# A change to a kernel

A Trainium2 kernel in raw Bass. Each change is traced through the code before it is run; then its result is given, and at the end why.

## The inputs

The reference program's inputs, by name, type and shape:

~~~text
x: float32 [16, 128, 128]
ctx_1024: float32 [16, 128, 128]
g_xattn: float32 [4]
g_ffn: float32 [4]
L0_xattn_W_proj: float32 [128, 128]
L0_xattn_b_proj: float32 [128]
L0_ffn_Wg: float32 [128, 8]
L0_ffn_W1: float32 [8, 128, 256]
L0_ffn_W2: float32 [8, 128, 256]
L0_ffn_W3: float32 [8, 256, 128]
L1_xattn_gamma_x: float32 [128]
L1_xattn_beta_x: float32 [128]
L1_xattn_gamma_l: float32 [128]
L1_xattn_beta_l: float32 [128]
L1_xattn_Wq: float32 [128, 512]
L1_xattn_Wkv: float32 [128, 1024]
L1_xattn_Wo: float32 [512, 128]
L1_ffn_router_w: float32 [16, 128]
L1_ffn_router_bias: float32 [16]
L1_ffn_up_proj: float32 [16, 128, 64]
L1_ffn_gate_proj: float32 [16, 128, 64]
L1_ffn_down_proj: float32 [16, 64, 128]
L1_ffn_sh_gate: float32 [128, 128]
L1_ffn_sh_up: float32 [128, 128]
L1_ffn_sh_down: float32 [128, 128]
L2_xattn_W_q: float32 [128, 128]
L2_xattn_b_q: float32 [128]
L2_xattn_W_k: float32 [128, 128]
L2_xattn_b_k: float32 [128]
L2_xattn_W_v: float32 [128, 128]
L2_xattn_b_v: float32 [128]
L2_xattn_W_out: float32 [128, 128]
L2_xattn_b_out: float32 [128]
L2_ffn_W_r: float32 [128, 128]
L2_ffn_W_k: float32 [128, 128]
L2_ffn_W_v: float32 [128, 128]
L2_ffn_mu_r: float32 [128]
L2_ffn_mu_k: float32 [128]
L3_xattn_Wq: float32 [128, 128]
L3_xattn_bq: float32 [128]
L3_xattn_Wk: float32 [128, 128]
L3_xattn_bk: float32 [128]
L3_xattn_Wv: float32 [128, 128]
L3_xattn_bv: float32 [128]
L3_xattn_Wo: float32 [128, 128]
L3_xattn_bo: float32 [128]
L3_ffn_Wr: float32 [8, 128]
L3_ffn_W1: float32 [8, 512, 128]
L3_ffn_b1: float32 [8, 512]
L3_ffn_W2: float32 [8, 128, 512]
L3_ffn_b2: float32 [8, 128]
~~~

## The kernel

This version passes the check below. Parts that the changes do not touch are left out, as marked.

~~~python
import concourse.bass as bass
from concourse import mybir
from contextlib import ExitStack
import numpy as np
FP32 = mybir.dt.float32
BF16 = mybir.dt.bfloat16
FP32R = mybir.dt.float32r
U32 = mybir.dt.uint32
I32 = mybir.dt.int32
ALU = mybir.AluOpType
ACT = mybir.ActivationFunctionType
AX = mybir.AxisListType
B, T, D = 16, 128, 128
# ... lines 14 to 19 left out
INNER = L1H * L1D
# ... lines 21 to 26 left out
SHARE = B * T
REGIONS = (E0 + 1, E1 + 1)
# ... lines 29 to 47 left out
    at, out = 0, {}
# ... lines 49 to 52 left out
def split(ap, b):
    return ap.rearrange("p (a b) -> p a b", b=b)
# ... lines 55 to 57 left out
def at(tile, b):
    if isinstance(b, int):
        return tile[:, b, :]
    return tile[:, bass.ds(b, 1), :].rearrange("p o n -> p (o n)")
def wait(eng, sem, value):
    if not isinstance(value, int) or value > 0:
        eng.wait_ge(sem, value)
# ... lines 65 to 68 left out
def walk(eng, stages):
    lags = [lag for _, lag in stages]
    for t in range(min(lags), max(lags) + B):
        for stage, lag in stages:
            if 0 <= t - lag < B:
                stage(t - lag, (t - lag) % 2)
# ... lines 75 to 82 left out
        self.nc, self.core, self.held, self.following, self.cleared = nc, core, [], [], False
    def new(self, prefix, text, following=False):
        made = [self.nc.alloc_semaphore(f"{prefix}_{name}") for name in text.split()]
        if following:
            self.following += made
        else:
            self.held += made
        return made
# ... lines 91 to 100 left out
        self.cleared = True
# ... lines 102 to 105 left out
def set_up(nc, ctx, k, a):
    def sb(name, shape, dt=FP32):
        return ctx.enter_context(nc.sbuf_tensor(name, shape, dt))
    k.x = sb("x_tok", [T, B, D])
    k.ctx = sb("ctx_tok", [T, B, D])
    k.ctxT = sb("ctx_feat", [D, B, T])
    k.xT = sb("xhat_feat", [D, B, T])
    k.rows_t = sb("rows", [128, width(ROWS)])
    k.rows = views(k.rows_t, ROWS)
    k.cols_t = sb("cols", [128, width(COLS)])
    k.cols = views(k.cols_t, COLS)
# ... lines 117 to 145 left out
    k.omu = sb("one_minus_mu", [128, 2])
# ... lines 147 to 152 left out
    k.to = sb("block_to", [T, RING], U32)
    k.small = sb("small", [128, 256])
    k.bank = ctx.enter_context(nc.psum_tensor("banks", [128, 8, 512], FP32))
def scratch(nc, ctx, k):
    k.e, k.pT, k.work, k.mid = (ctx.enter_context(nc.sbuf_tensor(name, shape, FP32)) for name, shape in (
# ... lines 158 to 172 left out
    t.past = p[0:n_experts, 0:t.blocks]
    t.over_limit = p[0:n_experts, 64:64 + SHARE // T]
    t.need, t.coef = p[0:n_experts, 96:97], p[0:n_experts, 97:98]
    t.mix = split(p[:, 128:128 + 3 * B], B)
# ... lines 177 to 276 left out
def load_block(nc, sems, k, a, ld):
    s = Semaphores()
    (s.zeroed, s.tanh, s.transposed, s.ctxT, s.ready, s.empty, s.order) = sems.new("load", """
        zeroed tanh transposed ctxT ready empty order""")
    c, rows = k.c, k.rows
    with nc.Block() as block:
# ... lines 283 to 303 left out
        def _(pe):
            pe.wait_ge(ld.consts, 16)
            pe.wait_ge(ld.rows, 32)
            for b in range(B):
                if b % 4 == 0:
                    pe.wait_ge(ld.ctx[b // 4], 16)
                last = nc.tensor.transpose(k.bank[:, b // 4, (b % 4) * T:(b % 4 + 1) * T], k.ctx[:, b, :], c["ident"])
# ... lines 311 to 346 left out
def small_head_attention(nc, sems, k, tag, src, masked, project, w_out, tg, tgb, w_gate, n_gate, ld, a, following=None):
# ... lines 348 to 350 left out
     s.ctxs, s.qkv, s.max, s.recip, s.biased, s.padded, s.kept) = sems.new(tag, """
        q keys shifted scores ots added logits_out xs2 otr exp pT ptr o oTp xh2 xT2 xh kT v xTp vpad pv
        oT out logits xhT ctxs qkv max recip biased padded kept""")
    c, cols = k.c, k.cols
    bank = k.bank
    MA, MB, PT = 6, 7, 4
    w = k.work
    qT = split(w[:, 0:256], T)
    kx = w[:, 1024:2048].rearrange("p (s j t) -> p s j t", s=2, j=HG)
    vpad = w[:, 2048:3072].rearrange("p (s h c) -> p s h c", s=2, h=NH)
    xh = split(w[:, 3072:3328], D)
    xhT = split(w[:, 3328:3584], T)
    kT = split(w[:, 3584:3840], T)
    ctxs = split(w[:, 3840:4096], T)
# ... lines 365 to 375 left out
    if w_gate is not None:
        routing_names(sems, tag, s)
        choose, place, rank, begin, count, mark, send = routing_steps(nc, k, s, ld, n_gate, 0)
# ... lines 379 to 384 left out
    with nc.Block() as block:
        @block.sync
        def _(sp):
            sems.clear_last(sp)
            if not project:
                half = SHARE // 128 * LINE // 2
                for part, region in enumerate([k.regions[0]] * REGIONS[0] + [k.regions[1]] * REGIONS[1]):
# ... lines 392 to 396 left out
                    from_ = (part if part <= E0 else part - REGIONS[0]) * SHARE
# ... lines 398 to 412 left out
        def _(pe):
            def scores(first):
                def stage(b, sl):
# ... lines 416 to 421 left out
                    for g in range(first, first + 2):
                        rows_ = slice(32 * g, 32 * g + 32)
                        last = nc.tensor.matmul(bank[:, g, :], qT[rows_, sl, :],
# ... lines 425 to 428 left out
            def output_transpose(b, sl):
# ... lines 430 to 434 left out
                for g in range(NG):
                    last = nc.tensor.transpose(bank[:, MB, g * 128:(g + 1) * 128], ots[:, g * 128:(g + 1) * 128],
                                               c["ident"])
                last.then_inc(s.otr, 1)
            def probs(first):
                def stage(b, sl):
                    wait(pe, s.exp, b + 1)
                    for g in range(first, first + 2):
# ... lines 443 to 445 left out
                        for j in range(HG):
                            h = g * HG + j
                            last = nc.tensor.transpose(bank[:, PT + g % 2, j * T:(j + 1) * T],
# ... lines 449 to 464 left out
            def in_T(b, sl):
# ... lines 466 to 473 left out
            def pv(b, sl):
                wait(pe, s.pT, b * NG + NG)
                wait(pe, s.vpad, b + 1)
                for g in range(NG):
                    for j in range(HG):
                        h = g * HG + j
                        last = nc.tensor.matmul(bank[32 * j:32 * j + 32, PT, g * T:(g + 1) * T], vpad[:, sl, h, :],
# ... lines 481 to 489 left out
            def qkv(b, sl):
# ... lines 491 to 504 left out
        def _(dve):
# ... lines 506 to 535 left out
            def stats_in(b, sl):
# ... lines 537 to 541 left out
            def norm_in(b, sl):
# ... lines 543 to 554 left out
            def values(b, sl):
# ... lines 556 to 566 left out
        def _(pool):
            pool.wait_ge(s.padded, 2)
            def dev_in(b, sl):
# ... lines 570 to 608 left out
        def _(act):
# ... lines 610 to 626 left out
            def in_T(b, sl):
# ... lines 628 to 656 left out
def latent_attention(nc, sems, k, ld, following):
# ... lines 658 to 660 left out
     s.logits, s.inv, s.max, s.nmax, s.xh, s.kept) = sems.new("a1", """
        ch lh v inT q k_ctx k_lat exp scores k1 kvT k2 t1 k3 t2 q1 v1 norm pT oT ptr pv added logits_out
        out xh2 xs2 xT2 logits inv max nmax xh kept""")
    c, cols, bank, w = k.c, k.cols, k.bank, k.work
    MA, MB, PT = 6, 7, 4
    qT = w[:, 0:1024].rearrange("p (s h t) -> p s h t", s=2, h=L1P)
    kT = w[:, 2048:4096].rearrange("p (s h t) -> p s h t", s=2, h=L1P)
# ... lines 668 to 672 left out
    ch, xh, lh, xh2, xs2 = (split(m[:, n * 256:(n + 1) * 256], 128) for n in range(5))
# ... lines 674 to 679 left out
    choose, place, rank, begin, count, mark, send = routing_steps(nc, k, s, ld, E1, 1)
# ... lines 681 to 689 left out
    with nc.Block() as block:
# ... lines 691 to 695 left out
        def _(pe):
            def in_T(b, sl):
# ... lines 698 to 702 left out
            def scores(half):
                def stage(b, sl):
# ... lines 705 to 708 left out
                    for p in range(2 * half, 2 * half + 2):
                        for par in range(2):
                            rows_ = slice(64 * par, 64 * par + 64)
                            last = nc.tensor.matmul(bank[:, 2 * half + par, (p % 2) * 256:(p % 2) * 256 + 256],
# ... lines 713 to 715 left out
            def project(weight, part, done, gate):
                def stage(b, sl):
                    gate(b)
                    for p in range(L1P):
                        last = nc.tensor.matmul(bank[:, MA, p * T:(p + 1) * T], k.w[weight][:, p * 128:(p + 1) * 128],
# ... lines 721 to 727 left out
            def values(i):
# ... lines 729 to 733 left out
            def probs(g0):
                def stage(b, sl):
                    for g in range(g0, g0 + 2):
# ... lines 737 to 740 left out
                        for j in range(4):
                            n = g * 4 + j
                            last = nc.tensor.transpose(bank[:, PT + g % 2, j * T:(j + 1) * T],
# ... lines 744 to 746 left out
            def pv(b, sl):
                wait(pe, s.pT, b * 4 + 4)
                wait(pe, s.v, 2 * b + 2)
                for p in range(L1P):
                    for i in range(2):
                        for par in range(2):
                            h = 2 * p + par
                            n = 4 * (p // 2) + 2 * par + p % 2
                            last = nc.tensor.matmul(bank[64 * par:64 * par + 64, PT, p * T:(p + 1) * T],
# ... lines 756 to 758 left out
            def out(b, sl):
# ... lines 760 to 763 left out
                for p in range(L1P):
                    last = nc.tensor.matmul(bank[:, MB, 0:D], oT[:, p * 128:(p + 1) * 128],
# ... lines 766 to 796 left out
        def _(dve):
            def normalise(b, sl):
# ... lines 799 to 801 left out
                for h in range(L1H):
                    part = k.e[:, sl, h * 256:(h + 1) * 256]
# ... lines 804 to 820 left out
            def values(b, sl):
# ... lines 822 to 829 left out
            def stats_in(b, sl):
# ... lines 831 to 833 left out
            def norm_in(b, sl):
# ... lines 835 to 862 left out
        def _(pool):
            def dev_in(b, sl):
# ... lines 865 to 891 left out
        def _(act):
            def in_T(b, sl):
                wait(act, s.inT, b + 1)
                wait(act, s.v1, 2 * (b - 1))
                for i, (gamma, beta) in enumerate((("gamma_x", "beta_x"), ("gamma_l", "beta_l"))):
                    last = nc.scalar.activation(kvT[:, sl, i * T:(i + 1) * T], bank[:, MA, i * T:(i + 1) * T], ACT.Identity,
                                                scale=cols[gamma], bias=cols[beta])
# ... lines 899 to 934 left out
            def values(b, sl):
# ... lines 936 to 941 left out
def expert_layer(nc, sems, k, tag, a, ld, layer, n, hidden, gated, ups, downs, gate, loaded, routed, table_bank):
    shared = layer == 1
    biased = not gated
# ... lines 945 to 947 left out
    (s.sums, s.steps, s.share, s.share_exp, s.xT, s.xT_out, s.up, s.hidT, s.y, s.y_out) = sems.new(tag, """
        sums steps share share_exp xT xT_out up hidT y y_out""", True)
# ... lines 950 to 956 left out
        s.sg, s.su, s.sgate, s.sh, s.sy, s.sadd, s.padded = sems.new(tag, "sg su sgate sh sy sadd padded", True)
    if layer == 2:
        (s.b2, s.to, s.scaled, s.summed) = sems.new(tag, "b2 to scaled summed", True)
# ... lines 960 to 962 left out
    bank, nb = k.bank, tile.blocks
# ... lines 964 to 975 left out
    xT = k.xT[:, :, :].rearrange("p b t -> p (b t)")
    count_at, end_at = bank[0:n, table_bank, 0:1], bank[0:n, table_bank, 1:2]
    line_at, expert_at = bank[0:1, table_bank, 64:64 + nb], bank[0:1, table_bank, 128:128 + nb]
    scaled = bank[:, :, 0:2 * D].rearrange("p q (j d) -> p q j d", j=2)
    why = "the table holds row numbers and offsets bounded by the number of experts"
    def registers(kind, ap, top):
        _, values = nc.values_load_multi_w_load_instructions(ap, engines=(kind,), min_val=0, max_val=top,
# ... lines 983 to 987 left out
    def sync(sp):
# ... lines 989 to 994 left out
        def load(m):
            if m > 0 and m % 8 == 0:
                c8 = min(8, nb - m)
                rows_.extend(registers(mybir.EngineType.SP, row_i[:, m:m + c8], REGIONS[layer % 2] * SHARE - T))
            if m >= RING:
                sp.wait_ge(s.xT, m - RING + 1)
                if not linear:
                    sp.wait_ge(s.to, m - RING + 1)
            sp.dma_start(tile.got[:, m % RING, :], region[bass.ds(rows_[m], T), :]).then_inc(got[m % RING], 16)
# ... lines 1004 to 1022 left out
    def shared_down(pe, q):
# ... lines 1024 to 1026 left out
        for i in range(4):
            last = nc.tensor.matmul(bank[:, 5 + q % 2, i * D:(i + 1) * D], tile.hidT[:, q % 2, i * T:(i + 1) * T],
# ... lines 1029 to 1049 left out
    def shared_add(dve, q):
        dve.wait_ge(s.sy, q + 1)
        xs = k.x[:, 4 * q:4 * q + 4, :].rearrange("p b d -> p (b d)")
        nc.vector.scalar_tensor_tensor(xs, bank[:, 5 + q % 2, :], gate, xs, ALU.mult, ALU.add).then_inc(s.sadd, 1)
    def shared_gated(dve, q):
# ... lines 1055 to 1058 left out
        nc.vector.tensor_tensor(tile.hidT[:, q % 2, :], tile.gate[:, q % 2, :], bank[:, 2 + q % 2, :],
                                ALU.mult).then_inc(s.sh, 1)
    def tensor(pe):
        pe.wait_ge(routed.pick, B)
        pe.wait_ge(routed.counted, B - 1)
        picks = [k.hist[:, 0, 0:n], k.hist[:, 1, 0:n]] + [k.pick[:, (B - 1) % 2, j, 0:n] for j in range(2)]
        for i, part in enumerate(picks):
            last = nc.tensor.matmul(count_at, part, k.ones[:, 0, 0:1], start=i == 0, stop=i == 3)
        last.then_inc(s.sums, 1)
# ... lines 1068 to 1074 left out
        nc.tensor.matmul(line_at, tile.coef, tile.past, start=True, stop=True)
        nc.tensor.matmul(expert_at, k.upto[0:n, E1 - 1:E1], tile.past, start=True, stop=True).then_inc(s.sums, 1)
# ... lines 1077 to 1090 left out
        def turn(m):
# ... lines 1092 to 1094 left out
            nc.tensor.transpose(bank[:, m % 2, 0:T], tile.got[:, m % RING, 0:D], k.c["ident"]).then_inc(s.xT, 1)
        def up(m):
# ... lines 1097 to 1100 left out
            if by_feature:
# ... lines 1102 to 1104 left out
                for i in range(4):
                    last = nc.tensor.matmul(bank[:, 2 + m % 4, i * T:(i + 1) * T],
                                            tile.weights[:, m % COPIES, i * 128:(i + 1) * 128], tile.gotT[:, m % 2, :],
                                            start=True, stop=True)
                last.then_inc(s.up, 1)
# ... lines 1110 to 1114 left out
        def hidden_T(m):
# ... lines 1116 to 1120 left out
            for i in range(chunks):
                last = nc.tensor.transpose(bank[:, 4 + m % 2, i * T:(i + 1) * T],
                                           tile.hid[:, m % 2, i * 128:(i + 1) * 128], k.c["ident"])
            last.then_inc(s.hT, 1)
        def down(m):
# ... lines 1126 to 1128 left out
            for i in range(chunks):
                last = nc.tensor.matmul(bank[:, 6 + m % 2, 0:D], tile.hidT[:, m % hidden_ring, i * T:(i + 1) * T],
                                        downs[:, bass.ds(offs[m] + (down_at + i * D), D)],
                                        start=i == 0, stop=i == chunks - 1)
            last.then_inc(s.y, 1)
# ... lines 1134 to 1146 left out
    def copy_weights(engine, kind, copy, offs, unit):
        engine.wait_ge(loaded[0], loaded[1])
        def step(m):
# ... lines 1150 to 1155 left out
            copy(tile.weights[:, m % COPIES, :], ups[:, bass.ds(offs[m] * unit, 512)]).then_inc(s.copied, 1)
        return step
    def exp_gap(act):
        act.wait_ge(s.share, SHARE_GAP)
        nc.scalar.activation(tile.mix[:, 1, :], tile.mix[:, 0, :], ACT.Exp).then_inc(s.share_exp, 1)
    def scalar(act):
# ... lines 1162 to 1166 left out
        def turned(m):
            act.wait_ge(s.xT, m + 1)
            if m > 1:
                act.wait_ge(s.up, m - 1)
            nc.scalar.activation(tile.gotT[:, m % 2, :], bank[:, m % 2, 0:T], ACT.Copy).then_inc(s.xT_out, 1)
# ... lines 1172 to 1179 left out
        def hidden_T(m):
# ... lines 1181 to 1185 left out
            if gated:
                nc.scalar.activation(tile.hidT[:, m % 2, 0:chunks * T], bank[:, 4 + m % 2, 0:chunks * T],
                                     ACT.Copy).then_inc(s.hidT, 1)
# ... lines 1189 to 1192 left out
            for i in range(chunks):
                last = nc.scalar.activation(tile.hidT[:, m % 3, i * T:(i + 1) * T], bank[:, 2 + m % 4, i * T:(i + 1) * T],
                                            ACT.Gelu, bias=k.cols["b1"][:, bass.ds(offs[m] + i, 1)])
            last.then_inc(s.hidT, 1)
        offs = []
        if biased:
            act.wait_ge(s.steps, OWN)
        if layer == 0:
            copied = copy_weights(act, mybir.EngineType.Activation,
                                  lambda to, from_: nc.scalar.activation(to, from_, ACT.Copy), [], 1)
# ... lines 1203 to 1205 left out
        for t in range(-1, nb + 2):
            if 0 <= t + 1 < nb:
                turned(t + 1)
            if gated and 0 <= t < nb:
# ... lines 1210 to 1212 left out
            if by_feature and not gated and 0 <= t < nb:
# ... lines 1214 to 1218 left out
        else:
            act.wait_ge(s.share, SHARE_ALL)
            for q in range(B // 2):
                act.wait_ge(both[q], 16)
                for j in range(2):
                    nc.scalar.activation(scaled[:, q, j, :], tile.both[:, 2 * q + 1, j, :], ACT.Copy,
                                         scale=k.shares[:, j, 2 * q + 1:2 * q + 2]).then_inc(s.scaled, 1)
    def vector(dve):
# ... lines 1227 to 1235 left out
        v.tensor_scalar(tile.coef, tile.need, -float(T), float(SHARE), ALU.mult, ALU.add).then_inc(s.steps, 1)
# ... lines 1237 to 1239 left out
        v.tensor_tensor(tile.past, k.numbers[0:n, 0, 0:nb], end_at.broadcast_to([n, nb]), ALU.is_ge).then_inc(s.steps, 1)
        dve.wait_ge(s.sums, TABLE)
        v.tensor_tensor(k.rows_i[0:1, 0:nb], line_at, k.numbers[0:1, 1, 0:nb], ALU.add).then_inc(s.steps, 1)
        v.tensor_scalar(k.offs_i[0:1, 0, 0:nb], expert_at, float(n - 1), float(up_step), ALU.min, ALU.mult).then_inc(s.steps, 1)
        if biased:
            v.tensor_scalar(k.offs_i[0:1, 1, 0:nb], expert_at, float(n - 1), float(PER), ALU.min,
                            ALU.mult).then_inc(s.steps, 1)
# ... lines 1247 to 1255 left out
        gap, ex, den = (tile.mix[:, i, :] for i in range(3))
        part = lambda j: k.top8[:, :, j:j + 1].rearrange("p b o -> p (b o)")
        shared_step = [0]
        def share(instruction):
            shared_step[0] += 1
            instruction.then_inc(s.share, 1)
            dve.wait_ge(s.share, shared_step[0])
        share(v.tensor_tensor(gap, part(1), part(0), ALU.subtract))
        share(v.tensor_scalar(gap, gap, -100.0, None, ALU.max))
        assert shared_step[0] == SHARE_GAP
        def shares():
            dve.wait_ge(s.share_exp, 1)
            share(v.tensor_scalar(den, ex, 1.0, None, ALU.add))
            share(v.reciprocal(den, den))
            share(v.tensor_scalar(k.shares[:, 0, :], den, gate, None, ALU.mult))
            share(v.tensor_tensor(k.shares[:, 1, :], ex, k.shares[:, 0, :], ALU.mult))
# ... lines 1272 to 1275 left out
        if biased:
            dve.wait_ge(s.b2, 16)
        def hidden_out(m):
            if by_feature:
# ... lines 1280 to 1282 left out
                v.tensor_tensor(tile.hidT[:, m % hidden_ring, 0:hidden], tile.gate[:, m % 2, 0:hidden],
                                bank[:, 2 + m % 4, hidden:2 * hidden], ALU.mult).then_inc(s.hidT, 1)
# ... lines 1285 to 1288 left out
            v.tensor_tensor(tile.hid[:, m % 2, 0:hidden], tile.gate[:, m % 2, 0:hidden],
                            bank[:, 2 + m % 2, hidden:2 * hidden], ALU.mult).then_inc(s.hid, 1)
        def destination(m):
# ... lines 1292 to 1294 left out
            v.tensor_scalar(k.to[:, m % RING:m % RING + 1], tile.got[:, m % RING, D:D + 1], float(TAGS - RING * T),
                            k.mine[:, m % RING:m % RING + 1], ALU.subtract, ALU.max).then_inc(s.to, 1)
        def result(m):
# ... lines 1298 to 1303 left out
            if not biased:
                v.tensor_copy(tile.y[:, m % RING, :], bank[:, 6 + m % 2, 0:D]).then_inc(s.y_out, 1)
                return
            v.tensor_tensor(tile.y[:, m % RING, :], bank[:, 6 + m % 2, 0:D], tile.b2[:, bass.ds(offs[m] * (D // PER), D)],
# ... lines 1308 to 1312 left out
        for t in range(nb + 2):
            if layer == 2 and t + COPIES - 1 < nb:
                copied(t + COPIES - 1)
            if t < nb:
                if gated:
# ... lines 1318 to 1324 left out
        else:
            for q in range(B // 2):
                own, other = k.x[:, 2 * q, :], k.x[:, 2 * q + 1, :]
                dve.wait_ge(both[q], 16)
                for j in range(2):
                    if j:
                        dve.wait_ge(s.summed, 4 * q + 1)
                    v.scalar_tensor_tensor(own, tile.both[:, 2 * q, j, :], k.shares[:, j, 2 * q:2 * q + 1], own,
                                           ALU.mult, ALU.add).then_inc(s.summed, 1)
                    dve.wait_ge(s.scaled, 2 * q + 2)
                    if j:
                        dve.wait_ge(s.summed, 4 * q + 2)
                    v.tensor_tensor(other, scaled[:, q, j, :], other, ALU.add).then_inc(s.summed, 1)
    def gpsimd(pool):
        if linear:
# ... lines 1340 to 1342 left out
            if shared:
                pool.wait_ge(s.sg, 4)
            sems.clear_own(pool)
        for m in range(0 if linear else nb):
            pool.wait_ge(s.to, m + 1)
            pool.wait_ge(s.y_out, m + 1)
            nc.gpsimd.indirect_dma_start(k.results, bass.IndirectOffsetOnAxis(k.to[:, m % RING:m % RING + 1], 0),
                                         tile.y[:, m % RING, :], None).then_inc(put[m % RING], 16)
    programs = Core()
    programs.sync, programs.tensor, programs.scalar, programs.vector, programs.gpsimd = sync, tensor, scalar, vector, gpsimd
    programs.shared_gate, programs.shared_up = shared_gate, shared_up
# ... lines 1354 to 1365 stand in the diff
    with nc.Block() as block:
        @block.sync
        def _(sp):
            sems.clear_last(sp)
        @block.tensor
        def _(pe):
            def in_T(b, sl):
                wait(pe, s.xh, b + 1)
# ... lines 1374 to 1397 stand in the diff
                wait(act, s.tt, b - 1)
# ... lines 1399 to 1405 stand in the diff
            pool.wait_ge(s.cleared, 1)
            def dev_in(b, sl):
                dev(pool, sl, b + 1)
            def square(b, sl):
# ... lines 1410 to 1416 stand in the diff
                stats(dve, at(k.x, b), sl, b + 1, s.xh)
# ... lines 1418 to 1436 stand in the diff
                wait(dve, s.added, b - 1)
                nc.vector.tensor_tensor(tt[:, sl, :], bank[:, 4 + sl, 0:D], sg[:, sl, :], ALU.mult).then_inc(s.tt, 1)
            def add(b, sl):
                wait(dve, s.tt, b + 1)
# ... lines 1441 to 1460 stand in the diff
    top8, ngt, mxv, rs, ri = (r[:, 1536 + 8 * n:1544 + 8 * n] for n in range(5))
    eqT, cwT = w[:, 6144:6144 + B], w[:, 6160:6160 + B]
    sn = norm_names(sems, "c3_in")
    stats, dev, norm = layer_norm_steps(nc, k, sn, *norm_scratch(k.small, 0))
    with nc.Block() as block:
        @block.tensor
        def _(pe):
            def in_T(b, sl):
                wait(pe, s.xh, b + 1)
                wait(pe, s.xhT, b - 1)
# ... lines 1471 to 1492 stand in the diff
            nc.tensor.transpose(bank[:, 7, 128:128 + B], eq, c["ident"][0:B, 0:B]).then_inc(s.eqT, 1)
            pe.wait_ge(s.eqT_out, 1)
            nc.tensor.matmul(bank[0:B, 7, 256:256 + T], eqT, c["earlier"], start=True, stop=True).then_inc(s.rank, 1)
            pe.wait_ge(s.cw, 1)
            nc.tensor.transpose(bank[:, 6, 128:128 + B], cw, c["ident"][0:B, 0:B]).then_inc(s.cwT, 1)
            pe.wait_ge(s.cwT_out, 1)
            nc.tensor.matmul(bank[0:B, 6, 256:256 + T], cwT, c["mirror"], start=True, stop=True).then_inc(s.cr, 1)
        @block.scalar
        def _(act):
            def in_T(b, sl):
                wait(act, s.xT, b + 1)
                wait(act, s.qkv, b - 1)
                nc.scalar.activation(xhT[:, sl, :], bank[:, sl, 0:T], ACT.Copy).then_inc(s.xhT, 1)
            def qk(b, sl):
                wait(act, s.qkv, b + 1)
                wait(act, s.g, b - 1)
                nc.scalar.activation(qT[:, sl, :], bank[:, 2 + sl, 0:T], ACT.Identity, bias=cols["b3q"])
                nc.scalar.activation(kT[:, sl, :], bank[:, 2 + sl, T:2 * T], ACT.Identity, bias=cols["b3k"]).then_inc(s.qk_out, 1)
            walk(act, [(qk, 2), (in_T, 0)])
            act.wait_ge(s.pen, 2)
            nc.scalar.activation(ex, tmp, ACT.Exp, accum_out=rs[:, 0:1]).then_inc(s.ex, 1)
        @block.gpsimd
        def _(pool):
            def dev_in(b, sl):
# ... lines 1517 to 1522 stand in the diff
            sems.clear_last(sp)
            def send(b, sl):
# ... lines 1525 to 1540 stand in the diff
                stats(dve, at(k.x, b), sl, b + 1, s.xh)
# ... lines 1542 to 1550 stand in the diff
                nc.vector.tensor_tensor(at(vtok, b), bank[:, 2 + sl, 256:384], k.rows["b3v"], ALU.add).then_inc(s.v, 1)
            def twice(b, sl):
# ... lines 1553 to 1566 stand in the diff
            step(v.max(top8, gm))
            fifth = top8[:, TOP_SHIFTS - 1:TOP_SHIFTS]
            v.tensor_scalar(eq, gm, fifth, None, ALU.is_equal).then_inc(s.eq, 1)
            step(v.tensor_scalar(gt, gm, fifth, None, ALU.is_gt))
            step(v.tensor_reduce(ngt[:, 0:1], gt, AX.X, ALU.add))
            dve.wait_ge(s.eqT, 1)
            v.tensor_copy(eqT, bank[:, 7, 128:128 + B]).then_inc(s.eqT_out, 1)
            dve.wait_ge(s.rank, 1)
            step(v.tensor_scalar(sel, bank[0:B, 7, 256:256 + T], ngt[:, 0:1], float(TOP_SHIFTS), ALU.add, ALU.is_lt))
            step(v.tensor_tensor(sel, sel, eq, ALU.mult))
            step(v.tensor_tensor(sel, sel, gt, ALU.add))
            step(v.tensor_scalar(pen, sel, -MASKED, MASKED, ALU.mult, ALU.add))
            dve.wait_ge(s.m, 1)
            step(v.tensor_tensor(tmp, m, pen, ALU.add))
            v.tensor_reduce(mxv[:, 0:1], tmp, AX.X, ALU.max).then_inc(s.pen, 1)
            dve.wait_ge(s.pen, 1)
            v.tensor_scalar(tmp, tmp, mxv[:, 0:1], None, ALU.subtract).then_inc(s.pen, 1)
            dve.wait_ge(s.ex, 1)
            step(v.reciprocal(ri[:, 0:1], rs[:, 0:1]))
            v.tensor_scalar(cw, ex, ri[:, 0:1], None, ALU.mult).then_inc(s.cw, 1)
            dve.wait_ge(s.cwT, 1)
# ... lines 1588 to 1597 stand in the diff
    vs, agg, xh2, xs2 = (split(w[:, 256 * n:256 * (n + 1)], 128) for n in range(4))
    so = norm_names(sems, "r3_out")
    routing_names(sems, "r3", s)
    choose, place, rank, begin, count, mark, send = routing_steps(nc, k, s, ld, E3, 2)
    then = following(s)
    st, mv, rstd = split(k.small[:, 0:24], 6), split(k.small[:, 24:32], 2), split(k.small[:, 32:40], 2)
    stats, dev, norm = layer_norm_steps(nc, k, so, st, mv, rstd)
    tg = k.tg[:, 3:4]
# ... lines 1606 to 1611 stand in the diff
        def _(pool):
            def sent(b, sl):
                send(pool, b)
            def deviations(b, sl):
                if b % 2 == 0:
                    two = slice(b % 4, b % 4 + 2)
                    wait(pool, so.var_eps, b + 2)
                    wait(pool, s.xh2, b - 2)
                    nc.gpsimd.tensor_tensor(rstd[:, two, 1:2], rstd[:, two, 0:1],
                                            k.half[:, 0:1].unsqueeze(1).broadcast_to([T, 2, 1]), ALU.pow).then_inc(so.rstd, 2)
            begin(pool)
            walk(pool, [(deviations, 0), (sent, 2)])
            then.gpsimd(pool)
        @block.tensor
        def _(pe):
            def mirror(b, sl):
                wait(pe, s.vs, b)
                nc.tensor.matmul(bank[:, 7, 0:D], c["mirror"], at(vtok, b), start=True, stop=True).then_inc(s.vm, 1)
# ... lines 1630 to 1635 stand in the diff
                wait(pe, s.added, b - 1)
                nc.tensor.matmul(bank[:, 2 + sl, 0:D], agg[:, sl, :], k.w["wo3"], start=True, stop=True).then_inc(s.out, 1)
            def next_T(b, sl):
                wait(pe, s.xh2, b + 1)
                wait(pe, s.xs2, b - 1)
                wait(pe, s.picked, b - 2)
                nc.tensor.transpose(bank[:, 4 + sl, 0:T], k.line[:, b % LINES, 0, 0:D], c["ident"]).then_inc(s.xT2, 1)
            def ranks(b, sl):
                wait(pe, s.xs2, min(b + 2, B))
                rank(pe, b, bank[:, 5 - sl, 256:256 + E3])
# ... lines 1646 to 1649 left out
            walk(pe, [(ranks, 6), (aggregate, 1), (logits, 5), (mirror, 0), (out, 1), (next_T, 4)])
            then.tensor(pe)
        @block.scalar
        def _(act):
            def mirrored(b, sl):
                wait(act, s.vm, b + 1)
                wait(act, s.agg, b - 1)
                nc.scalar.activation(vs[:, sl, :], bank[:, 7, 0:D], ACT.Copy).then_inc(s.vs, 1)
            def aggregated(b, sl):
                wait(act, s.agg, b + 1)
                wait(act, s.out, b - 1)
                nc.scalar.activation(agg[:, sl, :], bank[:, sl, 0:T], ACT.Copy).then_inc(s.agg_out, 1)
            def next_T(b, sl):
                wait(act, s.xT2, b + 1)
                wait(act, s.logits, b - 1)
                nc.scalar.activation(xs2[:, sl, :], bank[:, 4 + sl, 0:T], ACT.Copy).then_inc(s.xs2, 1)
            def logits(b, sl):
                wait_apart(act, k, s.logits, b + 1)
                nc.scalar.activation(at(k.logits, b)[:, 0:E3], bank[:, 6, 0:E3], ACT.Copy).then_inc(s.logits_out, 1)
            def marked(b, sl):
                wait(act, s.marked, 3)
                wait(act, ld.sent[b % LINES], lines_sent(2, b))
                nc.scalar.activation(k.line[:, b % LINES, :, D:D + 1], k.marks[:, b, :].unsqueeze(2),
                                     ACT.Copy).then_inc(s.tagged, 1)
            walk(act, [(logits, 5), (mirrored, 0), (next_T, 4), (marked, 4), (aggregated, 0)])
            then.scalar(act)
        @block.vector
        def _(dve):
            def add(b, sl):
                wait(dve, s.out, b + 1)
                nc.vector.scalar_tensor_tensor(at(k.x, b), bank[:, 2 + sl, 0:D], tg, at(k.x, b), ALU.mult,
                                               ALU.add).then_inc(s.added, 1)
            def stats_out(b, sl):
                wait(dve, s.added, b + 1)
                stats(dve, at(k.x, b), b % 4, b + 1, so.var_eps)
# ... lines 1685 to 1703 left out
            walk(dve, [(spread_out, 1), (add, 0), (placed, 4), (counted, 4), (stats_out, 0), (norm_out, 2),
                       (chosen, 3)])
            then.vector(dve)
def flamingo_layers(nc, a, out, until=8):
    ctx = ExitStack()
    with ctx:
# ... lines 1710 to 1712 left out
        scratch_g = nc.dram_tensor("shifted_rows", [B, T, 2 * T], FP32, kind="Internal").ap()
        scratch_c = nc.dram_tensor("circulant_rows", [B, 2 * T], FP32, kind="Internal").ap()
        ld = Semaphores()
        ld.consts, ld.rows, ld.out = (ctx.enter_context(nc.semaphore(f"dma_{name}")) for name in ("consts", "rows", "out"))
        ld.ctx = [ctx.enter_context(nc.semaphore(f"dma_ctx_{n}")) for n in range(4)]
        ld.x = [ctx.enter_context(nc.semaphore(f"dma_x_{n}")) for n in range(4)]
        k.passed = ctx.enter_context(nc.semaphore("passed"))
        ld.weights = [ctx.enter_context(nc.semaphore(f"dma_{name}")) for name, _ in a.weight_parts]
        w = k.w
        ld.sent = [ctx.enter_context(nc.semaphore(f"dma_lines_{n}")) for n in range(LINES)]
        ld.put = [ctx.enter_context(nc.semaphore(f"dma_results_{n}")) for n in range(RING)]
        ld.got = [ctx.enter_context(nc.semaphore(f"dma_blocks_{n}")) for n in range(RING)]
        ld.stored = [ctx.enter_context(nc.semaphore(f"dma_sorted_{n}")) for n in range(RING)]
        ld.late = [ctx.enter_context(nc.semaphore(f"dma_late_{n}")) for n in range(2)]
        ld.empty = [ctx.enter_context(nc.semaphore(f"dma_empty_{n}")) for n in range(2)]
# ... lines 1728 to 1734 left out
        with Sublayer(nc, k) as sems:
            small_head_attention(nc, sems, k, "a0", None, True, False, w["w_proj"], k.tg[:, 0:1], k.tgb[:, 0, :],
                                 w["wg0"], E0, ld, a, lambda routed: expert_layer(
                                     nc, sems, k, "f0", a, ld, 0, E0, H0, True, k.experts0.rearrange("p e n -> p (e n)"),
                                     None, k.tg[:, 4:5], (ld.weights[1], 48), routed, 4))
        with Sublayer(nc, k) as sems:
            latent_attention(nc, sems, k, ld, lambda routed: expert_layer(
                nc, sems, k, "f1", a, ld, 1, E1, H1, True, k.experts1[:, :, :].rearrange("p e n -> p (e n)"),
                None, k.tg[:, 5:6], (ld.weights[3], 80), routed, 4))
        with Sublayer(nc, k) as sems:
            small_head_attention(nc, sems, k, "a2", None, False, True, w["wo2"], k.tg[:, 2:3], k.tgb[:, 1, :],
                                 None, 0, ld, a)
        with Sublayer(nc, k) as sems:
            receptance_layer(nc, sems, k)
# ... lines 1749 to 1755 stand in the diff
            @block.sync
            def _(sp):
                for sem in k.used:
                    sp.sem_clear(sem)
                sp.wait_ge(ld.out, 128)
                for n, count in ((0, 16), (1, 48), (2, 16), (3, 80), (4, 16), (5, 16)):
                    sp.wait_ge(ld.weights[n], count)
# ... lines 1763 to 1767 left out
def shape_constants():
# ... lines 1769 to 1775 left out
    column = np.zeros((128, 2 * B - 1))
    column[:, B - 1] = 1.0 / 128
    consts = [np.eye(128), cos, sin, (p % 32) // DH == np.arange(HG)[None, :], p < t, (p + t) % 128 == 0, column,
# ... lines 1779 to 1782 left out
def kernel(**inputs):
# ... lines 1784 to 1789 left out
    wk, wv = wkv[:, :INNER], wkv[:, INNER:]
# ... lines 1791 to 1793 left out
    weights = [
        [i["L0_xattn_W_proj"].T, i["L0_ffn_Wg"]],
        [stack(i["L0_ffn_W1"]), stack(i["L0_ffn_W2"]), w3],
        [i["L1_xattn_Wq"], wk, wk[:, rotated], wv, tall(i["L1_xattn_Wo"]), i["L1_ffn_router_w"].T],
# ... lines 1798 to 1804 left out
    cols = [i[n].reshape(128, 1) for n in ("L1_xattn_gamma_x", "L1_xattn_beta_x", "L1_xattn_gamma_l", "L1_xattn_beta_l",
                                           "L2_xattn_b_q", "L2_xattn_b_k", "L2_ffn_mu_r", "L2_ffn_mu_k", "L3_xattn_bq",
                                           "L3_xattn_bk")]
    cols.append(i["L3_ffn_b1"].reshape(E3 * M3 // 128, 128).T)
# ... lines 1809 to 1811 left out
    arrays = {"x": i["x"], "ctx": i["ctx_1024"], "rows": np.concatenate(rows), "cols": cat(COLS, cols), "consts": consts,
# ... lines 1813 to 1821 left out
    a.x, a.ctx, a.rows, a.cols, a.consts, a.down, a.b2_3 = (
        dram[name] for name in ("x", "ctx", "rows", "cols", "consts", "down", "b2_3"))
# ... lines 1824 to 1828 left out
~~~

## The check

Each version is built for the chip and then run in the instruction-level simulator with its race detector on. The run must end, and the outputs must be finite and agree with the reference within bounds. A version can fail by a data race, a semaphore race, a deadlock, NaN or inf, wrong values, a read of memory that it has not written, or a refusal by the build. The simulator fills memory that was never written with NaN and refuses most reads of bytes that still belong to an earlier tile.

## Change 1, to the kernel above

~~~diff
--- before.py
+++ after.py
@@ -1354,12 +1354,13 @@
     return programs
 def receptance_layer(nc, sems, k):
     s = Semaphores()
-    (s.xh, s.xs, s.xT, s.xr, s.xk, s.kr, s.rk, s.ka, s.tt, s.kv, s.cleared, s.pk, s.sg, s.pr, s.added) = sems.new("f2", """
-        xh xs xT xr xk kr rk ka tt kv cleared pk sg pr added""")
+    (s.xh, s.xs, s.xT, s.kr, s.rk, s.ka, s.tt, s.kv, s.cleared, s.sg, s.added, s.scaled) = sems.new("f2", """
+        xh xs xT kr rk ka tt kv cleared sg added scaled""")
     c, cols, bank, w = k.c, k.cols, k.bank, k.work
     xh = split(w[:, 0:256], D)
     xs = w[:, 256:256 + 2 * 130].rearrange("p (s t) -> p s t", s=2)
-    pr, pk, xr, xk, sg, kr, ka, tt = (split(w[:, 1024 + 256 * n:1280 + 256 * n], T) for n in range(8))
+    sg, kr, ka, tt = (split(w[:, 1024 + 256 * n:1280 + 256 * n], T) for n in range(4))
+    wr_now, wr_past, wk_now, wk_past = (k.mid[:, D * n:D * n + D] for n in range(4))
     sn = norm_names(sems, "f2_in")
     stats, dev, norm = layer_norm_steps(nc, k, sn, *norm_scratch(k.small, 0))
     tg = k.tg[:, 6:7]
@@ -1374,24 +1375,28 @@
                 wait(pe, s.xs, b - 1)
                 nc.tensor.transpose(bank[:, sl, 0:T], xh[:, sl, :], c["ident"]).then_inc(s.xT, 1)
             def project(b, sl):
-                wait(pe, s.xr, b + 1)
-                wait(pe, s.xk, b + 1)
+                wait(pe, s.scaled, 4)
+                wait(pe, s.xs, b + 1)
                 wait(pe, s.kr, b - 1)
-                nc.tensor.matmul(bank[:, 2 + sl, 0:D], xr[:, sl, :], k.w["wr"], start=True, stop=True)
-                nc.tensor.matmul(bank[:, 2 + sl, D:2 * D], k.w["wk"], xk[:, sl, :], start=True, stop=True).then_inc(s.rk, 1)
+                now, past = xs[:, sl, 1:T + 1], xs[:, sl, 0:T]
+                nc.tensor.matmul(bank[:, 2 + sl, 0:D], now, wr_now, start=True, stop=False)
+                nc.tensor.matmul(bank[:, 2 + sl, 0:D], past, wr_past, start=False, stop=True)
+                nc.tensor.matmul(bank[:, 2 + sl, D:2 * D], wk_now, now, start=True, stop=False)
+                nc.tensor.matmul(bank[:, 2 + sl, D:2 * D], wk_past, past, start=False, stop=True).then_inc(s.rk, 1)
             def value(b, sl):
                 wait(pe, s.ka, b + 1)
                 wait(pe, s.tt, b - 1)
                 nc.tensor.matmul(bank[:, 4 + sl, 0:D], ka[:, sl, :], k.w["wv"], start=True, stop=True).then_inc(s.kv, 1)
-            walk(pe, [(value, 4), (in_T, 0), (project, 2)])
+            walk(pe, [(value, 2), (in_T, 0), (project, 1)])
         @block.scalar
         def _(act):
+            for to, weight, share in ((wr_now, "wr", cols["mu_r"]), (wr_past, "wr", k.omu[:, 0:1]),
+                                      (wk_now, "wk", cols["mu_k"]), (wk_past, "wk", k.omu[:, 1:2])):
+                nc.scalar.activation(to, k.w[weight], ACT.Copy, scale=share).then_inc(s.scaled, 1)
             act.wait_ge(s.cleared, 1)
             def in_T(b, sl):
                 wait(act, s.xT, b + 1)
-                wait(act, s.xr, b - 1)
-                wait(act, s.xk, b - 1)
-                wait(act, s.pk, b - 1)
+                wait(act, s.rk, b - 1)
                 nc.scalar.activation(xs[:, sl, 1:T + 1], bank[:, sl, 0:T], ACT.Copy).then_inc(s.xs, 1)
             def gates(b, sl):
                 wait(act, s.rk, b + 1)
@@ -1399,7 +1404,7 @@
                 wait(act, s.ka, b - 1)
                 nc.scalar.activation(sg[:, sl, :], bank[:, 2 + sl, 0:D], ACT.Sigmoid).then_inc(s.sg, 1)
                 nc.scalar.activation(kr[:, sl, :], bank[:, 2 + sl, D:2 * D], ACT.Relu).then_inc(s.kr, 1)
-            walk(act, [(gates, 3), (in_T, 0)])
+            walk(act, [(in_T, 0), (gates, 1)])
         @block.gpsimd
         def _(pool):
             nc.gpsimd.memset(xs, 0.0).then_inc(s.cleared, 1)
@@ -1410,7 +1415,7 @@
                 wait(pool, s.kr, b + 1)
                 wait(pool, s.kv, b - 1)
                 nc.gpsimd.tensor_tensor(ka[:, sl, :], kr[:, sl, :], kr[:, sl, :], ALU.mult).then_inc(s.ka, 1)
-            walk(pool, [(dev_in, 0), (square, 4)])
+            walk(pool, [(dev_in, 0), (square, 2)])
         @block.vector
         def _(dve):
             def stats_in(b, sl):
@@ -1418,19 +1423,6 @@
             def norm_in(b, sl):
                 wait(dve, s.xT, b - 1)
                 norm(dve, xh[:, sl, :], at(k.x, b), sl, b + 1).then_inc(s.xh, 1)
-            def previous(b, sl):
-                wait(dve, s.xs, b + 1)
-                wait(dve, s.xk, b - 1)
-                nc.vector.tensor_scalar(pr[:, sl, :], xs[:, sl, 0:T], k.omu[:, 0:1], None, ALU.mult).then_inc(s.pr, 1)
-                nc.vector.tensor_scalar(pk[:, sl, :], xs[:, sl, 0:T], k.omu[:, 1:2], None, ALU.mult).then_inc(s.pk, 1)
-            def mix(b, sl):
-                wait(dve, s.rk, b - 1)
-                wait(dve, s.pr, b + 1)
-                nc.vector.scalar_tensor_tensor(xr[:, sl, :], xs[:, sl, 1:T + 1], cols["mu_r"], pr[:, sl, :], ALU.mult,
-                                               ALU.add).then_inc(s.xr, 1)
-                wait(dve, s.pk, b + 1)
-                nc.vector.scalar_tensor_tensor(xk[:, sl, :], xs[:, sl, 1:T + 1], cols["mu_k"], pk[:, sl, :], ALU.mult,
-                                               ALU.add).then_inc(s.xk, 1)
             def gated(b, sl):
                 wait(dve, s.kv, b + 1)
                 wait(dve, s.sg, b + 1)
@@ -1441,20 +1433,20 @@
                 wait(dve, s.xh, b + 1)
                 nc.vector.scalar_tensor_tensor(at(k.x, b), tt[:, sl, :], tg, at(k.x, b), ALU.mult,
                                                ALU.add).then_inc(s.added, 1)
-            walk(dve, [(stats_in, 0), (norm_in, 1), (mix, 3), (previous, 2), (add, 6), (gated, 5)])
+            walk(dve, [(stats_in, 0), (norm_in, 1), (add, 5), (gated, 4)])
 def correlation_block(nc, sems, k, scratch_g, scratch_c):
     s = Semaphores()
-    (s.xh, s.xhT, s.xT, s.ctxs, s.qk_out, s.v, s.qkv, s.g2, s.g, s.skew, s.mean, s.m, s.all_mean, s.eq,
+    (s.xh, s.xhT, s.xT, s.qk_out, s.v, s.qkv, s.g2, s.g, s.mean, s.m, s.all_mean, s.eq,
      s.eqT, s.eqT_out, s.rank, s.cw, s.cwT, s.cwT_out, s.cr, s.pen, s.ex, s.biased, s.sent0, s.sent1,
-     s.cr2, s.sent_c, s.circ, s.step) = sems.new("c3", """
-        xh xhT xT ctxs qk_out v qkv g2 g skew mean m all_mean eq eqT eqT_out rank cw cwT cwT_out cr pen
-        ex biased sent0 sent1 cr2 sent_c circ step""")
+     s.cr2, s.sent_c, s.step) = sems.new("c3", """
+        xh xhT xT qk_out v qkv g2 g mean m all_mean eq eqT eqT_out rank cw cwT cwT_out cr pen
+        ex biased sent0 sent1 cr2 sent_c step""")
+    skewed = sems.new("c3", "skew0 skew1 skew2 skew3")
     c, cols, bank, w = k.c, k.cols, k.bank, k.work
-    xh, xhT, qT, kT, ctxs = (split(w[:, 256 * n:256 * (n + 1)], 128) for n in range(5))
+    xh, xhT, qT, kT = (split(w[:, 256 * n:256 * (n + 1)], 128) for n in range(4))
     g2 = w[:, 1280:1792].rearrange("p (s r t) -> p s r t", s=2, r=2)
     vtok = w[:, 2048:4096].rearrange("p (b d) -> p b d", b=B)
     skew = k.e[:, 0, :].rearrange("p (b t) -> p b t", b=B)
-    circ = k.pT[:, :].rearrange("p (b t) -> p b t", b=B)
     r = w[0:B, 4096:8192]
     m, gm, gt, eq, sel, pen, ex, cw, tmp = (r[:, 128 * n:128 * (n + 1)] for n in range(9))
     cr2 = split(r[:, 1280:1536], T)
@@ -1471,22 +1463,20 @@
                 nc.tensor.transpose(bank[:, sl, 0:T], xh[:, sl, :], c["ident"]).then_inc(s.xT, 1)
             def project(b, sl):
                 wait(pe, s.xhT, b + 1)
-                wait(pe, s.ctxs, b + 1)
                 wait(pe, s.qk_out, b - 1)
                 wait(pe, s.v, b - 1)
                 nc.tensor.matmul(bank[:, 2 + sl, 0:T], k.w["wq3"], xhT[:, sl, :], start=True, stop=True)
-                nc.tensor.matmul(bank[:, 2 + sl, T:2 * T], k.w["wk3"], ctxs[:, sl, :], start=True, stop=True)
-                nc.tensor.matmul(bank[:, 2 + sl, 256:384], ctxs[:, sl, :], k.w["wv3"], start=True, stop=True).then_inc(s.qkv, 1)
+                nc.tensor.matmul(bank[:, 2 + sl, T:2 * T], k.w["wk3"], at(k.ctxT, b), start=True, stop=True)
+                nc.tensor.matmul(bank[:, 2 + sl, 256:384], at(k.ctxT, b), k.w["wv3"], start=True, stop=True).then_inc(s.qkv, 1)
             def products(b, sl):
                 wait(pe, s.qk_out, b + 1)
                 wait(pe, s.g2, b - 1)
                 nc.tensor.matmul(bank[:, 4 + sl, 0:T], kT[:, sl, :], qT[:, sl, :], start=True, stop=True).then_inc(s.g, 1)
-            walk(pe, [(in_T, 0), (products, 3), (project, 1)])
-            pe.wait_ge(s.skew, 16)
-            for b in range(B):
-                last = nc.tensor.matmul(bank[0:B, 6, 0:T], c["column"][:, B - 1 - b:2 * B - 1 - b], skew[:, b, :],
-                                        start=b == 0, stop=b == B - 1)
-            last.then_inc(s.mean, 1)
+            def means(b, sl):
+                pe.wait_ge(skewed[b % 4], 16 * (b // 4) + 16)
+                nc.tensor.matmul(bank[0:B, 6, 0:T], c["column"][:, B - 1 - b:2 * B - 1 - b], skew[:, b, :],
+                                 start=b == 0, stop=b == B - 1).then_inc(s.mean, 1)
+            walk(pe, [(in_T, 0), (products, 3), (project, 1), (means, 8)])
             pe.wait_ge(s.m, 1)
             nc.tensor.matmul(bank[0:B, 7, 0:T], c["mean"][0:B, :], m, start=True, stop=True).then_inc(s.all_mean, 1)
             pe.wait_ge(s.eq, 1)
@@ -1517,6 +1507,7 @@
                 dev(pool, sl, b + 1)
             walk(pool, [(dev_in, 0)])
             pool.wait_ge(s.xh, B)
+            pool.wait_ge(s.cr2, 1)
             nc.gpsimd.tensor_tensor(k.x[:, :, :], k.x[:, :, :], over(k.tgb[:, 2, :], B, 1), ALU.add).then_inc(s.biased, 1)
         @block.sync
         def _(sp):
@@ -1525,16 +1516,17 @@
                 wait(sp, s.g2, b + 1)
                 dst = scratch_g[b] if isinstance(b, int) else scratch_g[bass.ds(b, 1)].rearrange("o t n -> (o t) n")
                 sp.dma_start(dst, g2[:, sl, :, :].rearrange("p r t -> p (r t)")).then_inc((s.sent0, s.sent1)[sl], 16)
-            walk(sp, [(send, 0)])
-            sp.wait_ge((s.sent0, s.sent1)[0], 16 * B // 2)
-            sp.wait_ge((s.sent0, s.sent1)[1], 16 * B // 2)
             row = 2 * T
-            sp.dma_start(skew, bass.AP(scratch_g.tensor, 0, [[row + 1, T], [T * row, B], [1, T]])).then_inc(s.skew, 16)
+            def load(b, sl):
+                sp.wait_ge((s.sent0, s.sent1)[sl], 8 * (b - sl) + 16)
+                if b >= 4:
+                    sp.wait_ge(skewed[b % 4], 16 * (b // 4))
+                sp.dma_start(skew[:, b, :], bass.AP(scratch_g.tensor, b * T * row,
+                                                    [[row + 1, T], [1, T]])).then_inc(skewed[b % 4], 16)
+            walk(sp, [(send, 0), (load, 1)])
             sp.wait_ge(s.cr2, 1)
             sp.dma_start(scratch_c, cr2.rearrange("p r t -> p (r t)")).then_inc(s.sent_c, 16)
             sp.wait_ge(s.sent_c, 16)
-            sp.dma_start(circ, bass.AP(scratch_c.tensor, 0, [[1, T], [row, B], [1, T]])).then_inc(s.circ, 16)
-            sp.wait_ge(s.circ, 16)
         @block.vector
         def _(dve):
             def stats_in(b, sl):
@@ -1542,9 +1534,6 @@
             def norm_in(b, sl):
                 wait(dve, s.xT, b - 1)
                 norm(dve, xh[:, sl, :], at(k.x, b), sl, b + 1).then_inc(s.xh, 1)
-            def context(b, sl):
-                wait(dve, s.qkv, b - 1)
-                nc.vector.tensor_copy(ctxs[:, sl, :], at(k.ctxT, b)).then_inc(s.ctxs, 1)
             def values(b, sl):
                 wait(dve, s.qkv, b + 1)
                 wait(dve, s.qk_out, b + 1)
@@ -1553,14 +1542,14 @@
                 wait(dve, s.g, b + 1)
                 wait(dve, (s.sent0, s.sent1)[sl], 8 * (b - sl))
                 nc.vector.tensor_copy(g2[:, sl, :, :], over(bank[:, 4 + sl, 0:T], 2, 1)).then_inc(s.g2, 1)
-            walk(dve, [(stats_in, 0), (norm_in, 1), (values, 5), (twice, 6), (context, 2)])
+            walk(dve, [(stats_in, 0), (norm_in, 1), (values, 5), (twice, 6)])
             v = nc.vector
             done = [0]
             def step(instruction):
                 done[0] += 1
                 instruction.then_inc(s.step, 1)
                 dve.wait_ge(s.step, done[0])
-            dve.wait_ge(s.mean, 1)
+            dve.wait_ge(s.mean, B)
             v.tensor_copy(m, bank[0:B, 6, 0:T]).then_inc(s.m, 1)
             dve.wait_ge(s.all_mean, 1)
             step(v.tensor_copy(gm, bank[0:B, 7, 0:T]))
@@ -1588,10 +1577,12 @@
             v.tensor_copy(cwT, bank[:, 6, 128:128 + B]).then_inc(s.cwT_out, 1)
             dve.wait_ge(s.cr, 1)
             v.tensor_copy(cr2, over(bank[0:B, 6, 256:256 + T], 2, 1)).then_inc(s.cr2, 1)
-def roll_block(nc, sems, k, ld, following):
+PARTS = (0, 2, 6, 11, B)
+def roll_block(nc, sems, k, ld, scratch_c, following):
     s = Semaphores()
     (s.xs2, s.vs, s.vm, s.agg_out, s.agg, s.added, s.out, s.xh2, s.xT2, s.logits_out, s.logits) = sems.new("r3", """
         xs2 vs vm agg_out agg added out xh2 xT2 logits_out logits""")
+    s.circ = sems.new("r3", "circ0 circ1 circ2 circ3")
     c, bank, w = k.c, k.bank, k.work
     vtok = w[:, 2048:4096].rearrange("p (b d) -> p b d", b=B)
     circ = k.pT[:, :].rearrange("p (b t) -> p b t", b=B)
@@ -1606,6 +1597,10 @@
     with nc.Block(no_gpsimd_drain=True) as block:
         @block.sync
         def _(sp):
+            for part in range(4):
+                from_, to = PARTS[part:part + 2]
+                sp.dma_start(circ[:, from_:to, :], bass.AP(scratch_c.tensor, from_ * 2 * T,
+                                                           [[1, T], [2 * T, to - from_], [1, T]])).then_inc(s.circ[part], 16)
             sems.clear_last(sp)
             then.sync(sp)
         @block.gpsimd
@@ -1630,6 +1625,8 @@
             def aggregate(b, sl):
                 wait(pe, s.vs, b + 1)
                 wait(pe, s.agg_out, b - 1)
+                if b in PARTS:
+                    pe.wait_ge(s.circ[PARTS.index(b)], 16)
                 nc.tensor.matmul(bank[:, sl, 0:T], vs[:, sl, :], at(circ, b), start=True, stop=True).then_inc(s.agg, 1)
             def out(b, sl):
                 wait(pe, s.agg_out, b + 1)
@@ -1749,7 +1746,7 @@
         with Sublayer(nc, k) as sems:
             correlation_block(nc, sems, k, scratch_g, scratch_c)
         with Sublayer(nc, k) as sems:
-            roll_block(nc, sems, k, ld, lambda routed: expert_layer(
+            roll_block(nc, sems, k, ld, scratch_c, lambda routed: expert_layer(
                 nc, sems, k, "f3", a, ld, 2, E3, M3, False, w["w1_3"], w["w2_3"], k.tg[:, 7:8], (ld.weights[5], 16),
                 routed, 7))
         with nc.Block(no_gpsimd_drain=True) as block:
~~~

### Trace

1. The hunks in order, without judgement.
 - f2 names: drops `xr xk pk pr`, adds `scaled`. `sg, kr, ka, tt` now fill w[:,1024:2048], and four scaled weights go in `k.mid[:, 0:512]`.
 - f2 tensor: `project` becomes four matmuls into bank 2+sl, reading `xs`. The lags become value 2, project 1.
 - f2 scalar: four scaling activations, `in_T` waits on `s.rk`, lags 0 and 1. Pool: square at lag 2. Vector: `previous` and `mix` go, add 5, gated 4.
 - c3 names: `ctxs skew circ` go, and four `skewed` semaphores come. `project` reads `k.ctxT`. `means` joins the PE walk on bank 6.
 - c3 Pool waits on `s.cr2`. SP loads `skew` per b and no longer loads `circ`. Vector drops `context` and waits `s.mean` at 16.
 - r3: `PARTS`, four `s.circ` semaphores, four loads of `circ` on SP, and a wait in `aggregate`. The caller passes `scratch_c`.

2. Names. f2 has twelve targets and twelve words in the same order, ending `cleared sg added scaled`. c3 has 27 of each, ending `cr2 sent_c step`, and `skewed` and `s.circ` take four each. The printed code has no remaining use of f2's `s.xr` and `s.pk` or of c3's `s.skew`, `s.ctxs` and `s.circ`. Semaphore totals move by -3, +1 and +4. The full total cannot be formed from the printed lines, and growth is small.

3. Scaled weights: arithmetic and operands. The old values were xr = mu·now + (1-mu)·past with mu per feature, which is the partition. Scaling row d of `wr` by `cols["mu_r"]` or `k.omu[:, 0:1]` therefore gives the same product with `now` or `past` as the stationary operand. For wk the weight is stationary, [feature, out], and the rows carry mu again. `ACT.Copy` with a [128,1] scale is a form that the `scaled` activation in the expert layer also uses, and the Trainium skill's ScalarE page allows a per-partition pointer scale.

4. Who writes the inputs of those activations? `k.w["wr"]` and `k.w["wk"]` were read by PE here with no load wait in this function, so the load is settled in an earlier block; `k.omu` was likewise read by the vector engine without one. ACT enters after the same block boundary. The unseen writers stand before this function. `k.mid` was scratch of earlier sublayers, whose blocks have ended. The a2 call passes no `following`. PE waits `s.scaled` at 4 before its first read.

5. PSUM groups in f2. Columns 0:D get start then stop, then D:2D get start then stop. Does the second start spoil the first sum? The Trainium skill's PSUM page says the start clears bits over the bank and leaves data. The first group is complete by then, so its sum stays.

6. `xs` lifetime. ACT `in_T(b)` writes slot sl after `s.rk` >= b-1. For b=2 that is 1, so project(0), whose last matmul increments, has finished reading; for b=15 it is 14, project(13). PE waits `s.xs` >= b+1. Column 0 of each slot comes from Pool's memset, which ACT awaits through `s.cleared` before the first `s.xs`. `past` is columns 0:128 and `now` 1:129 of 130.

7. f2 slots and lags. Bank 2+sl is rewritten after `s.kr` >= b-1, and kr follows sg on ACT. Does gates(b), needing `s.tt` >= b-1, form a cycle? gated(b-2) runs at vector trip b+2 and needs value(b-2), PE trip b. That needs square(b-2), Pool trip b, and gates(b-2), ACT trip b-1. The vector trip b+2 first does norm_in(b+1), needing xT >= b, in_T(b-1), PE trip b-1, and dev(b+1) at Pool trip b+1 after square(b-2). Nothing points back at gates(b). For the last trip, gated(15) is at t=19 and add(15) at t=20, after tt reaches 16. add(15) also waits `s.xh`. No cycle.

8. c3 `project` with `ctxT`. `context` only copied `at(k.ctxT, b)` to `ctxs`, so shapes [D,T] stay. Removed with it is a wait on `s.qkv` that guarded the copy slots. `values` keeps its own qkv and qk_out waits, and project keeps `s.qk_out` and `s.v`, so bank 2+sl is not shared by two engines.

9. SP send and load. load(b) waits `sent[sl]` >= 8(b-sl)+16: b=0 gives 16, b=1 gives 16, b=2 gives 32, b=7 gives 64, b=15 gives 128. Can two sends of a slot be in flight and mix the count? `twice(b)` waits `sent[sl]` >= 8(b-sl), and send(b) needs g2 >= b+1, so send(b-2) has landed first. The full count is therefore reached only when send(b) lands. The source offset is b·128·256, with p·257+t at most 32766 under 32768: exactly row p, column p+t of block b, with no touch of block b+1.

10. `skewed`. load(4) waits `skewed[0]` >= 16 before adding again, load(12) waits 48. means(b) waits 16·(b//4)+16: b=0 16, b=6 32 on skewed[1], b=15 64 on skewed[3]. Each value has one meaning.

11. Does `means` in the walk block PE forever? means(b) at PE trip b+8 needs load(b), SP trip b+1, behind send(b+1). That needs twice(b+1) at vector trip b+7, whose needs are products(b+1), PE trip b+4, norm_in(b+6) with xT >= b+5, PE trip b+4, and values(b+2), project at PE trip b+3. All lie before trip b+8. Last: means(15) at t=23, twice(15) at vector t=21 and load(15) at SP t=16.

12. Accumulation over interleaved trips. `in_T` uses banks 0–1, project 2–3, products 4–5, means 6. No start strikes bank 6 between b=0 and b=15. Vector waits `s.mean` at B=16, the sixteenth increment, then reads. The later transpose and matmul into bank 6 follow `s.cw`, long after `s.m`. This closes.

13. Pool now adds the bias after `s.cr2`. The chain to cr2 never waits on `s.biased` in the printed code, and `s.xh` >= B still covers the norm reads. This block is a plain `nc.Block()`, so the next sublayer starts behind its end; `no_gpsimd_drain` belongs to r3.

14. r3 `circ`. SP issues four loads first, with no wait. `scratch_c` was written by a DMA that SP awaited through `s.sent_c` in c3. Element p+t is at most 254 of 256. Slices 0:2, 2:6, 6:11, 11:16 cover all b, and the bytes are `k.pT`, where c3 no longer touches anything. `aggregate` waits at b = 0, 2, 6, 11 with indices 0 to 3; b runs upward as plain ints, so b=5 is covered by part 1 and b=15 by part 3. `clear_last` after the loads clears by name the previous sublayer's semaphores; its body is left out.

15. Weighing. No fault was followed to a failure. The riskiest new access is the per-b read of `scratch_g` soon after its write, closed by `sp.wait_ge((s.sent0, s.sent1)[sl], 8 * (b - sl) + 16)`. Next is the ACT read of the weights, resting on an earlier unseen load wait. The forecast is a pass.

Verdict before the run: it passes the check (chance of passing: 88 in 100).

### Result

The version passed the check.

## Why change 1 passed

A near version deadlocked:

~~~text
DeadlockException: Deadlock detected!
simulate(): machine quiescent with 5 timeline(s) still parked — deadlock:
  Core 0: DVE waits for an instruction of its own.
  Core 0: DVE is stuck at I-15209 (EventSemaphore, just before kernel.py:1434): f2_tt (Sem247) is 0 and must be >= 1. DVE I-15216 (TensorTensor, kernel.py:1430) would add 1, but comes 5 instructions after this wait, on the same engine; 15 more instructions would add to it.
[cut]
~~~

From that version to this one:

~~~diff
--- before.py
+++ after.py
@@ -1434,5 +1434,5 @@
                 nc.vector.scalar_tensor_tensor(at(k.x, b), tt[:, sl, :], tg, at(k.x, b), ALU.mult,
                                                ALU.add).then_inc(s.added, 1)
-            walk(dve, [(stats_in, 0), (add, 4), (norm_in, 1), (gated, 4)])
+            walk(dve, [(stats_in, 0), (norm_in, 1), (add, 5), (gated, 4)])
 def correlation_block(nc, sems, k, scratch_g, scratch_c):
     s = Semaphores()
~~~

The change re-times the receptance layer, and its most fragile line is `walk(dve, [(stats_in, 0), (norm_in, 1), (add, 5), (gated, 4)])`. `walk` runs the stages of one trip in the order listed. `add(b)` does `wait(dve, s.tt, b + 1)`, and only `gated(b)`, on the same engine, increments `s.tt` through `.then_inc(s.tt, 1)`. So `gated(b)` must be issued before `add(b)`.

With lags 4 and 5, `gated(0)` runs at t=4 and `add(0)` at t=5; for b=15 the trips are 19 and 20. In the other direction, `gated(b)` waits for `s.added` at b-1, which `add(b-2)` supplies at trip b+3, before `gated(b)` at trip b+4.

The near version listed `(add, 4)` ahead of `(gated, 4)`. At t=4, `add(0)` waited before `gated(0)` had been issued. The message shows this: `f2_tt` is 0 and must be >= 1, and the TensorTensor I-15216 that would add 1 comes 5 instructions after the wait on DVE, with 15 more behind it. That makes 16, one for each b.

The rule comes from the code and the message: a wait blocks its engine, so an increment queued behind it there cannot satisfy it. The passing run does not settle behaviour on the chip.

The trace in hindsight. Step 7 decided it: it places `gated(15)` at t=19 and `add(15)` at t=20, though its question was about `gates(b)` and it checks this pair only at the last trip. The same one-trip gap holds for every b.

Step 10 is false in "b=6 32 on skewed[1]": 6 % 4 is 2, so `means(6)` waits for 32 on `skewed[2]`. The value 32 is right, and the conclusion stands.

Step 4 rested on left-out weight and `k.omu` writers, and step 14 on the left-out body of `clear_last`. The pass settles both for the simulator; the chip was not run.

To carry over. When lags in a `walk` list are shortened, check for each pair of stages on one engine that the increment a wait needs is issued before that wait, counting the lag, the list order within a trip and the value waited for (b + 1 or b - 1).
